# A change to a kernel

A Trainium2 kernel in raw Bass. Each change is traced through the code before it is run; then its result is given, and at the end why.

## The inputs

From the reference program:

~~~python
kernel_name = 'mk_decoder_postln_d2_seqx_r4_8d17c4'
~~~

The reference program's inputs, by name, type and shape:

~~~text
x: float32 [8, 256, 256]
ctx_768: float32 [8, 256, 192]
mask_BxS_bf1: bool [8, 256]
mask_BxS2_bf1: bool [8, 256]
L0_attn_in_proj_w: float32 [1024, 256]
L0_attn_conv_w: float32 [512, 1, 4]
L0_attn_conv_b: float32 [512]
L0_attn_x_proj_w: float32 [33, 512]
L0_attn_dt_proj_w: float32 [512, 1]
L0_attn_dt_proj_b: float32 [512]
L0_attn_A_log: float32 [512, 16]
L0_attn_D: float32 [512]
L0_attn_out_proj_w: float32 [256, 512]
L0_xattn_Wq: float32 [256, 512]
L0_xattn_Wk: float32 [192, 512]
L0_xattn_Wv: float32 [192, 512]
L0_xattn_Wo: float32 [512, 256]
L0_xattn_bo: float32 [256]
L0_ffn_gate_w: float32 [16, 256]
L0_ffn_w1: float32 [16, 256, 1024]
L0_ffn_w2: float32 [16, 1024, 256]
L1_attn_ln1_scale: float32 [256]
L1_attn_ln1_bias: float32 [256]
L1_attn_wq: float32 [256, 16, 16]
L1_attn_wk: float32 [256, 16, 16]
L1_attn_wv: float32 [256, 16, 16]
L1_attn_wo: float32 [16, 16, 256]
L1_attn_ln2_scale: float32 [256]
L1_attn_ln2_bias: float32 [256]
L1_attn_w1: float32 [256, 1024]
L1_attn_b1: float32 [1024]
L1_attn_w2: float32 [1024, 256]
L1_attn_b2: float32 [256]
L1_xattn_Wq: float32 [256, 128]
L1_xattn_Wk: float32 [192, 128]
L1_xattn_Wv: float32 [192, 256]
L1_xattn_W_film_in: float32 [256, 512]
L1_xattn_b_film_in: float32 [512]
L1_xattn_W_film_out: float32 [256, 512]
L1_xattn_b_film_out: float32 [512]
L1_xattn_g_norm_in: float32 [256]
L1_xattn_b_norm_in: float32 [256]
L1_xattn_g_norm_out: float32 [256]
L1_xattn_b_norm_out: float32 [256]
L1_xattn_g_ffn: float32 [256]
L1_xattn_b_ffn: float32 [256]
L1_xattn_W1: float32 [256, 1024]
L1_xattn_b1: float32 [1024]
L1_xattn_W2: float32 [1024, 256]
L1_xattn_b2: float32 [256]
L1_xattn_log_dt: float32 [256]
L1_xattn_A_re: float32 [256, 64]
L1_xattn_A_im: float32 [256, 64]
L1_xattn_C_re: float32 [256, 64]
L1_xattn_C_im: float32 [256, 64]
L1_xattn_D_skip: float32 [256]
L1_xattn_mod_gate: float32 []
L1_ffn_w_q: float32 [256, 2048]
L1_ffn_bn_gamma: float32 [2048]
L1_ffn_bn_beta: float32 [2048]
L1_ffn_keys: float32 [8, 64, 2, 128]
L1_ffn_down_embed: float32 [4096, 256]
L1_ffn_up_embed: float32 [4096, 256]
~~~

## The kernel

This version passes the check below. Parts that the changes do not touch are left out, as marked.

~~~python
from contextlib import ExitStack, contextmanager
import numpy as np
import concourse.bass as bass
from concourse import mybir
P = 128
B, S, D = 8, 256, 256
T = B * S
NT = T // P
KD = D // P
G4 = 512
F32 = mybir.dt.float32
BF16 = mybir.dt.bfloat16
I32 = mybir.dt.int32
# ... lines 14 to 20 left out
    def __init__(self, eng, sem):
        self.eng, self.sem, self.n, self.base = eng, sem, 0, 0
    def link(self, ins):
        self.n += 1
        ins.then_inc(self.sem, 1)
        self.eng.wait_ge(self.sem, self.base + self.n)
# ... lines 27 to 42 left out
    def __init__(self, nc, name):
        self.nc, self.name, self.ctx, self.dmas = nc, name, ExitStack(), 0
# ... lines 45 to 49 left out
    def sb(self, name, shape, dt=F32):
        return self.ctx.enter_context(self.nc.sbuf_tensor(f"{self.name}_{name}", shape, dt))
    def ps(self, name, shape, dt=F32):
        return self.ctx.enter_context(self.nc.psum_tensor(f"{self.name}_{name}", shape, dt))
    def sem(self, name):
        self.semaphores.append(self.nc.alloc_semaphore(f"{self.name}_{name}"))
        return self.semaphores[-1]
    def block(self):
        return self.nc.Block(f"{self.name}_block")
class Loads:
    def __init__(self, nc, name, pairs):
        self.pairs = list(pairs)
        self.loaded = nc.alloc_semaphore(f"{name}_in_place")
    def issue(self, sp):
        for dst, src in self.pairs:
            sp.dma_start(dst, src).then_inc(self.loaded, 16)
    def issue_one(self, sp, n):
        sp.dma_start(*self.pairs[n]).then_inc(self.loaded, 16)
    def wait(self, eng):
        eng.wait_ge(self.loaded, 16 * len(self.pairs))
class Inputs:
    def __init__(self, nc, name):
        self.nc, self.name, self.buffers, self.pairs = nc, name, ExitStack(), []
    def sb(self, name, shape, dt=F32):
        return self.buffers.enter_context(self.nc.sbuf_tensor(f"{self.name}_{name}", shape, dt, side="right"))
    def ready(self):
        self.loads = Loads(self.nc, f"{self.name}_inputs", self.pairs)
        return self
    def free(self):
        self.buffers.close()
EPS5, EPS6 = P, P + 1
# ... lines 81 to 84 left out
def stage_load(nc, io, X, XT, ident, with_x):
    loads = [(XT[:], io["xT"].rearrange("(k p) t -> p k t", p=P)), (ident[:], io["ident"])]
    loads = Loads(nc, "first", loads + ([load_tokens(io, X)] if with_x else []))
    with Stage(nc, "load") as st:
        with st.block() as block:
            @block.sync
            def _(sp):
                loads.issue(sp)
                loads.wait(sp)
# ... lines 94 to 97 left out
            def _(sp):
                sp.dma_start(out.rearrange("b (h p) d -> p (b h) d", p=P), X[:]).then_inc(stored, 16)
                sp.wait_ge(stored, 16)
# ... lines 101 to 104 left out
def products(nc, name, jobs, loads, dve_only=False, ahead=(), beside=None, evictor_needs=()):
    with Stage(nc, name) as st:
        BANKS = 8
# ... lines 108 to 120 left out
            def _(sp):
                for x in ahead:
                    x.issue(sp)
# ... lines 124 to 138 left out
                def _(pool):
                    beside.gpsimd(pool)
            @block.scalar
            def _(act):
                if beside:
                    beside.scalar(act)
                for n, (out, _, evacuate) in enumerate(jobs):
                    if not by_vector(n):
                        act.wait_ge(product_ready, n + 1)
                        evacuate(act, out, bank(n, out)).then_inc(even_read, 1)
            @block.vector
            def _(v):
                if beside:
                    beside.vector(v)
                for x in evictor_needs:
                    x.wait(v)
                for n, (out, _, evacuate) in enumerate(jobs):
                    if by_vector(n):
                        v.wait_ge(product_ready, n + 1)
                        evacuate(v, out, bank(n, out)).then_inc(odd_read, 1)
def copy_out(eng, out, product):
    if len(out.shape) == 3:
        product = product.rearrange("p (a b) -> p a b", a=out.shape[1])
# ... lines 162 to 164 left out
def finish_norm(nc, name, X, XT, ident, residual, total=None, base=None, out=None, also=None, eps=EPS5,
                scale=None, bias=None, needs=(), affine=None):
# ... lines 167 to 172 left out
        TP = st.ps("TP", [P, 2, 512])
        raw = st.sb("raw", [P, 2, 6])
        MV = st.sb("MV", [P, NT, 2])
        RS = st.sb("RS", [P, NT])
        stats_ready = st.sem("stats_ready")
        std_ready = st.sem("std_ready")
        residual_ready = st.sem("residual_ready")
        residual_read = st.sem("residual_read")
        normed = st.sem("normed")
        turned = st.sem("turned")
        turned_read = st.sem("turned_read")
        dve_chain = st.sem("dve_chain")
# ... lines 185 to 229 left out
                def _(pool):
                    ch = Chain(pool, pool_chain)
                    for x in needs:
                        x.wait(pool)
                    for t in range(NT):
                        pool.wait_ge(normed, t + 1)
                        ch.link(pool.tensor_tensor(out(t), out(t), affine[:, 0, :], ALU.mult))
                        pool.tensor_tensor(out(t), out(t), affine[:, 1, :], ALU.add)
# ... lines 238 to 254 left out
GT = 4
POOL_TILE = 1
class NormBeside:
    def __init__(self, nc, st, x, out, ident):
        self.x, self.out, self.ident = x, out, ident
        self.raw = st.sb("norm_raw", [P, NT, 6])
        self.MV = st.sb("norm_MV", [P, NT, 2])
        self.RS = st.sb("norm_RS", [P, NT])
        self.stats_ready = st.sem("norm_stats_ready")
        self.std_ready = st.sem("norm_std_ready")
        self.scale_ready = st.sem("norm_scale_ready")
        self.chain = st.sem("norm_chain")
# ... lines 267 to 269 left out
        ch = Chain(v, self.chain)
# ... lines 271 to 281 left out
    def gpsimd(self, pool):
        pool.wait_ge(self.scale_ready, 1)
        for t in range(1, NT, 2):
            self.apply(pool, t)
    def scalar(self, act):
# ... lines 287 to 293 stand in the diff
        MV = st.sb("MV", [P, NT, 2])
        RS = st.sb("RS", [P, NT])
        stats_ready = st.sem("stats_ready")
        std_ready = st.sem("std_ready")
        scale_ready = st.sem("scale_ready")
        normed_dve = st.sem("normed_dve")
        normed_pool = st.sem("normed_pool")
        turned = st.sem("turned")
        turned_read = st.sem("turned_read")
        dve_chain = st.sem("dve_chain")
        def apply(eng, t):
            return eng.tensor_scalar(out[:, t, :], x[:, t, :], MV[:, t, 0:1], RS[:, t:t + 1], ALU.subtract, ALU.mult)
        with st.block() as block:
            @block.sync
            def _(sp):
                if loads:
# ... lines 310 to 317 stand in the diff
                    for g in range(NT // GT):
                        sp.wait_ge(normed_dve, (g + 1) * (GT - 1))
                        sp.wait_ge(normed_pool, g + 1)
                        tiles = slice(g * GT, (g + 1) * GT)
                        sp.dma_start(tiles_out[:, tiles, :], out[:, tiles, :]).then_inc(stored, 16)
                    sp.wait_ge(stored, 16 * (NT // GT))
# ... lines 324 to 338 stand in the diff
                        for a in range(GT):
                            ins = v.bn_aggr(MV[:, g * GT + a, :], raw[:, g * GT + a, :])
                        ins.then_inc(stats_ready, 1)
                    if g:
                        tiles = slice((g - 1) * GT, g * GT)
                        v.wait_ge(std_ready, g)
                        v.reciprocal(RS[:, tiles], RS[:, tiles]).then_inc(scale_ready, 1)
                        v.wait_ge(scale_ready, g)
# ... lines 347 to 366 stand in the diff
                            pe.wait_ge(normed_pool, t // GT + 1)
                        else:
                            pe.wait_ge(normed_dve, t // GT * (GT - 1) + t % GT + (t % GT < POOL_TILE))
# ... lines 370 to 375 left out
            def _(act):
                if loads:
                    loads.wait(act)
                for g in range(NT // GT + 1):
# ... lines 380 to 383 left out
                    if g and XT is not None:
                        for t in range((g - 1) * GT, g * GT):
# ... lines 386 to 390 left out
                            else:
                                for k in range(KD):
                                    ins = act.activation(XT[:, k, tok], TP[:, t % 4, k * P:(k + 1) * P], ACT.Identity,
                                                         scale=scale[:, k:k + 1], bias=bias[:, k:k + 1])
                                ins.then_inc(turned_read, 1)
DI, DS, DC = 512, 16, 4
NCH = DI // P
# ... lines 398 to 403 stand in the diff
        WO = outer.enter_context(nc.sbuf_tensor("mamba_WO", [P, NCH, D], F32))
        with Stage(nc, "mamba") as st:
            DU = st.sb("DU", [P, NPASS, HALF])
            E = st.sb("E", [P, NPASS, HALF])
            BC = st.sb("BC", [P, T])
            CW = st.sb("CW", [P, NCH, DC])
            VEC = st.sb("VEC", [P, 4, NCH])
            AA = st.sb("AA", [P, NPASS, DS])
# ... lines 412 to 414 left out
            with Stage(nc, "mamba_in") as s2:
                W = s2.sb("W", [P, KD, 2 * DI])
# ... lines 417 to 424 left out
                loaded = s2.sem("loaded")
# ... lines 426 to 428 left out
                gated = s2.sem("gated")
                proj_ready = s2.sem("proj_ready")
                bc_read = s2.sem("bc_read")
                exp_ready = s2.sem("exp_ready")
# ... lines 433 to 438 stand in the diff
                    return buf[:, 2 * c + g // 2, (g % 2) * G4:(g % 2 + 1) * G4]
                with s2.block() as block:
# ... lines 441 to 447 stand in the diff
                        sp.dma_start(VEC[:], io["L0_attn_vec"]).then_inc(loaded, 16)
# ... lines 449 to 456 stand in the diff
                    NLOAD = 7 * 16
                    @block.tensor
                    def _(pe):
                        pe.wait_ge(w_loaded, 16)
                        def project(g):
# ... lines 462 to 467 left out
                            for dst, w, m in ((PP, WBC, 2 * DS), (DP, WD, P)):
                                for c in range(NCH):
# ... lines 470 to 475 stand in the diff
                                n = g * NCH + c
# ... lines 477 to 536 left out
            with Stage(nc, "scan") as s3:
                NROW = (T // G4) * DS
                NG = T // G4
                TB = G4 // P
                ON_ACT = TB - 1
# ... lines 542 to 546 left out
                CT = s3.sb("CT", [P, T // P, DS])
                YS = s3.sb("YS", [P, ON_ACT, DI])
# ... lines 549 to 551 left out
                YT = s3.ps("YT", [P, ON_ACT, DI])
                TP = s3.ps("TP", [P, SLOTS, DI])
# ... lines 554 to 560 left out
                turned = s3.sem("turned")
# ... lines 562 to 755 left out
    x.WK = x.sb("WK", [P, 2, INNER])
# ... lines 757 to 762 left out
        QT = st.sb("QT", [P, NIN, T])
        WO = st.sb("WO", [P, NIN, D])
# ... lines 765 to 787 left out
def attention(nc, ident, QT, KT, V, X, BO, out_loads):
    NU = B * NIN
    SCALE = float(DH) ** -0.5
    with Stage(nc, "attn") as st:
# ... lines 792 to 795 left out
        SM = st.sb("SM", [P, NU, 4])
        SC = st.ps("SC", [P, 2, 4, S])
        TP = st.ps("TP", [P, 2, 2, S])
# ... lines 799 to 804 left out
        turned = st.sem("turned")
# ... lines 806 to 809 left out
        dve_chain = st.sem("dve_chain")
# ... lines 811 to 877 left out
            def _(pool):
                out_loads.wait(pool)
                add_row(pool, X, BO)
                for m in range(NU):
                    pool.wait_ge(sum_ready, m + 1)
                    if m >= 2:
                        pool.wait_ge(turned, 2 * (m - 1))
                    pool.tensor_tensor(PN[:, m % 2], PR[:, m % 2], SM[:, m, :].rearrange("p (j o) -> p j o", o=1).to_broadcast([P, 4, S]),
                                       ALU.mult).then_inc(probs_ready, 1)
# ... lines 887 to 908 left out
NE, HID = 16, 1024
GPAD = 32
CAP = int(1.25 * T / NE)
SLOTS = NE * CAP
HC_ = CAP // 2
NHID = HID // P
NST = 64
LO = 16
NF = 2 * 2
MAGIC = 1.5 * 2 ** 23
TURN = 6.2831845
HI = S // LO
LB = P // HI
SINE_STEPS = (5, 7, 10)
class S4dTables:
    def __init__(self, keep, st, io):
        self.io = io
        self.UU = keep.sb("UU", [P, D, LO])
        self.VV = keep.sb("VV", [P, D, LO])
        self.U2 = st.sb("U2", [P, D, LO])
        self.TT = st.sb("TT", [P, D, LO])
# ... lines 930 to 936 left out
        self.loaded = st.sem("tables_loaded")
# ... lines 938 to 942 left out
        self.moduli_ready = st.sem("moduli_ready")
# ... lines 944 to 949 stand in the diff
        sp.dma_start(self.PAR[:], self.io["L1_xattn_s4d"]).then_inc(self.loaded, 16)
        sp.dma_start(self.COL[:], self.io["phases"]).then_inc(self.loaded, 16)
    def powers(self, act, out, x, func, step, bias=0.0):
        for l in range(LO):
# ... lines 954 to 975 left out
    def exponents(self, v):
        ch = self.small = Chain(v, self.small_chain)
# ... lines 978 to 983 left out
        W = self.W
# ... lines 985 to 996 left out
        ch = self.small
        th, s1, s2, s3, t4, t5, er, ei, nr, ni, a2, t11 = (self.W[:, i, :] for i in range(12))
# ... lines 999 to 1019 left out
    def gpsimd_program(self, pool):
        ch = Chain(pool, self.pool_chain)
# ... lines 1022 to 1030 left out
        for n, (x, modulus) in enumerate(((self.UU, self.HIGH), (self.U2, self.HIGH), (self.VV, self.LOW))):
            pool.wait_ge(self.sine_ready, n + 1)
            ch.link(pool.tensor_tensor(x[:], x[:], modulus[:], ALU.mult))
        pool.wait_ge(self.factor_ready, 1)
# ... lines 1035 to 1114 stand in the diff
        LS = st.sb("LS", [P, G4])
        TRI = st.sb("TRI", [P, 2, P])
        EI = st.sb("EI", [P, NE])
        TI = st.sb("TI", [P, NT])
        ZERO = tables.BOTH[:].rearrange("p x d l -> p (x d l)")[:, 0:SLOTS // P * D]
        MX = st.sb("MX", [P, NT, 8])
# ... lines 1121 to 1123 left out
        SM = st.sb("SM", [P, NT])
# ... lines 1125 to 1133 left out
        loaded = st.sem("loaded")
# ... lines 1135 to 1145 left out
        dve_chain = st.sem("dve_chain")
        def logits(t):
            return LP[:, t % (G4 // P), t // (G4 // P), 0:NE]
        with st.block() as block:
            @block.sync
            def _(sp):
                sp.dma_start(GW[:], io["L0_ffn_gateT"].rearrange("(k p) n -> p k n", p=P)).then_inc(loaded, 16)
                sp.dma_start(TRI[:], io["tri"]).then_inc(loaded, 16)
                sp.dma_start(EI[:], io["expert_numbers"]).then_inc(loaded, 16)
                sp.dma_start(TI[:], io["spill_rows"]).then_inc(loaded, 16)
                tables.load(sp)
                sp.wait_ge(zero_ready, 1)
                sp.dma_start(dispatch[0:SLOTS, :].rearrange("(p r) d -> p (r d)", p=P), ZERO).then_inc(zeroed, 16)
                first_loads.issue(sp)
# ... lines 1160 to 1174 left out
            def _(act):
                tables.steps_in_route(act)
                act.wait_ge(max_ready, 1)
                for t in range(NT):
                    ins = act.activation(EX[:, t, :], logits(t), ACT.Exp, bias=NM[:, t:t + 1], accum_out=SM[:, t:t + 1])
                ins.then_inc(exp_ready, 1)
                for n in range(3):
                    tables.phases(act, n)
# ... lines 1183 to 1227 left out
            def _(pool):
                pool.wait_ge(routed, 1)
                pool.wait_ge(zeroed, 16)
                for t in range(NT):
# ... lines 1232 to 1239 stand in the diff
        YS = st.sb("YS", [P, 2, KD, CAP])
# ... lines 1241 to 1248 stand in the diff
        turned = st.sem("turned")
        turned_read = st.sem("turned_read")
# ... lines 1251 to 1254 left out
        ys_copied = st.sem("ys_copied")
        y_turned = st.sem("y_turned")
        y_copied = st.sem("y_copied")
        with st.block() as block:
            @block.sync
            def _(sp):
# ... lines 1261 to 1263 left out
                for e in range(NE):
                    if e >= 2:
                        sp.wait_ge(y_ready, e - 1)
                    sp.dma_start(XE[:, e % 2], dispatch[e * CAP:(e + 1) * CAP, :].rearrange("(a p) d -> p a d", p=HC_)).then_inc(x_loaded[e % 2], 16)
                    if e >= 2:
                        sp.dma_start(W1[:, e % 2], io["L0_ffn_w1"][e].rearrange("(k p) n -> p k n", p=P)).then_inc(w_loaded[e % 2], 16)
                        sp.dma_start(W2[:, e % 2], io["L0_ffn_w2"][e].rearrange("(k p) n -> p k n", p=P)).then_inc(w_loaded[e % 2], 16)
# ... lines 1271 to 1279 stand in the diff
                    pe.wait_ge(x_loaded[e % 2], 16 * (e // 2 + 1))
                    if e:
                        pe.wait_ge(turned_read, e)
# ... lines 1283 to 1287 left out
                def turn_back(e):
                    pe.wait_ge(ys_copied, e + 1)
                    if e:
                        pe.wait_ge(y_copied, e)
                    for a in range(2):
# ... lines 1293 to 1298 stand in the diff
                        pe.wait_ge(w_loaded[e % 2], 32 * (e // 2))
                    else:
                        first_loads.wait(pe)
                    pe.wait_ge(turned_read, e + 1)
                    for q in range(NHID // 2):
# ... lines 1304 to 1306 left out
                        for a in range(2):
                            c = 2 * q + a
                            for k in range(KD):
                                ins = pe.matmul(HP[:, q, a * CAP:(a + 1) * CAP], W1[:, e % 2, k, c * P:(c + 1) * P], XET[:, e % 2, k, :],
                                                start=(k == 0), stop=(k == KD - 1))
                        ins.then_inc(hid_ready, 1)
                    if e + 1 < NE:
# ... lines 1314 to 1326 stand in the diff
            def relu_out(e, q):
                return HT[:, e % 2, 2 * q:2 * q + 2, :], HP[:, q, 0:2 * CAP].rearrange("p (a n) -> p a n", a=2)
            @block.scalar
            def _(act):
                for e in range(NE):
# ... lines 1332 to 1336 left out
                        act.activation(out, hid, ACT.Relu).then_inc(relu_act, 1)
# ... lines 1338 to 1344 stand in the diff
                def take(e):
                    v.wait_ge(turned, e + 1)
                    if e >= 2:
                        v.wait_ge(hid_ready, 4 * (e - 1))
                    v.tensor_copy(XET[:, e % 2].rearrange("p k n -> p (k n)"), TP[:, 0:KD * CAP]).then_inc(turned_read, 1)
                def answers_out(e):
                    v.wait_ge(y_turned, e + 1)
# ... lines 1352 to 1357 stand in the diff
                        v.wait_ge(hid_ready, 4 * e + q + 1)
# ... lines 1359 to 1362 left out
                    if e + 1 < NE:
# ... lines 1364 to 1369 stand in the diff
                tables.gpsimd_program(pool)
LH, LD = 16, 16
LPAD = 32
LC = LH * LPAD // P
# ... lines 1374 to 1381 left out
def mlp(nc, name, XT, W1, B1, HT, func, loads, base, B2, ahead):
    with Stage(nc, name) as st:
        ring = st.ps("ring", [P, 8, G4])
        ready = st.sem("ready")
        read = st.sem("read")
        steps = [(g, c) for g in range(T // G4) for c in range(NHID)]
        with st.block() as block:
# ... lines 1389 to 1399 left out
            def _(sp):
                ahead.issue(sp)
            @block.gpsimd
            def _(pool):
                loads.wait(pool)
                add_row(pool, base, B2)
            @block.scalar
            def _(act):
                loads.wait(act)
                for n, (g, c) in enumerate(steps):
                    act.wait_ge(ready, n + 1)
                    act.activation(HT[:, c, g * G4:(g + 1) * G4], ring[:, n % 8, :], func, bias=B1[:, 0, c:c + 1]).then_inc(read, 1)
def mlp_product(HT, W2):
    def product(pe, t, out):
        for c in range(NHID):
# ... lines 1415 to 1420 stand in the diff
        WO = st.sb("WO", [P, KD, D])
        X1 = st.sb("X1", [P, NT, D])
        W2 = st.sb("W2", [P, NHID, D])
        B2 = st.sb("B2", [P, D])
        W1 = st.sb("W1", [P, KD, HID])
# ... lines 1426 to 1428 left out
        with Stage(nc, "pg") as s1:
            QT = s1.sb("QT", [P, LC, T])
            KT = s1.sb("KT", [P, LC, T])
            VA = s1.sb("VA", [P, NT, LH, 2 * LD])
            WQ = s1.sb("WQ", [P, KD, LC * P])
            WK = s1.sb("WK", [P, KD, LC * P])
# ... lines 1435 to 1447 stand in the diff
                    pool.memset(VA[:].rearrange("p t h d -> p (t h) d")[:, :, LD:2 * LD], 1.0)
            jobs = []
            for g in range(T // G4):
                tok = slice(g * G4, (g + 1) * G4)
                for W, OUT, phi in ((WQ, QT, phi_out), (WK, KT, phi_or_zero(KEPS))):
                    for c in range(LC):
                        jobs.append((OUT[:, c, tok], [(W[:, k, c * P:(c + 1) * P], XT[:, k, tok]) for k in range(KD)], phi))
            def value_out(v, out, product):
# ... lines 1456 to 1461 stand in the diff
        def out_product(pe, t, out):
            for k in range(KD):
                ins = pe.matmul(out, XT[:, k, t * P:(t + 1) * P], WO[:, k, :], start=(k == 0), stop=(k == KD - 1))
            return ins
        with Stage(nc, "ph") as s1:
            HT = s1.sb("HT", [P, NHID, T])
            with Stage(nc, "pi") as s2:
                YT = s2.sb("YT", [P, KD, T])
# ... lines 1470 to 1477 left out
        TP = st.ps("TP", [P, 4, 512])
        turned = st.sem("turned")
        read = st.sem("read")
        with st.block() as block:
            @block.tensor
            def _(pe):
                for t in range(NT):
                    if t >= 4:
                        pe.wait_ge(read, t - 3)
                    for k in range(KD):
                        ins = pe.transpose(TP[:, t % 4, k * P:(k + 1) * P], Y[:, t, k * P:(k + 1) * P], ident[:, 0:P])
                    ins.then_inc(turned, 1)
            @block.scalar
            def _(act):
                for t in range(NT):
                    act.wait_ge(turned, t + 1)
                    act.activation(YT[:, :, t * P:(t + 1) * P], TP[:, t % 4, 0:D].rearrange("p (k n) -> p k n", k=KD), ACT.Copy).then_inc(read, 1)
# ... lines 1495 to 1503 left out
        TP = st.ps("TP", [P, 2, 512])
# ... lines 1505 to 1510 left out
        turned = st.sem("turned")
        normed = st.sem("normed")
        dve_chain = st.sem("dve_chain")
# ... lines 1514 to 1572 left out
            def _(pool):
                for m in range(NU):
                    pool.wait_ge(rest_copied, m + 1)
                    corners = A[:, m % 2, HALF:LHC, 0:3:2, :]
                    tri = MASK[:, 0, :].rearrange("p (h a q) -> p h a q", h=1, a=1).to_broadcast([P, LHC - HALF, 2, P])
                    pool.tensor_tensor(corners, corners, tri, ALU.mult).then_inc(rest_masked, 1)
# ... lines 1579 to 1617 left out
            HT = s1.sb("HT", [P, NHID, T])
            W1 = s1.sb("W1", [P, KD, HID])
            B1 = s1.sb("B1", [P, 1, NHID])
            W2 = s1.sb("W2", [P, NHID, D])
            B2 = s1.sb("B2", [P, D])
            LN = s1.sb("LN", [P, 2, KD])
# ... lines 1624 to 1639 left out
    x.WK = x.sb("WK", [P, 2, P])
# ... lines 1641 to 1647 left out
        QT = st.sb("QT", [P, T])
# ... lines 1649 to 1661 left out
        CT, WQ, WK, WV, M8 = inputs.CT, inputs.WQ, inputs.WK, inputs.WV, inputs.M8
# ... lines 1663 to 1673 left out
                def _(v):
                    v.tensor_scalar(TM[:], M8[:, 0, :], 1.0 / XH, None, ALU.mult)
                    v.tensor_scalar(MB[:], M8[:, 1, :], -MASKED, MASKED, ALU.mult, ALU.add)
# ... lines 1677 to 1687 left out
        TP = st.ps("TP", [P, 2, 2, D])
# ... lines 1689 to 1700 left out
        scale_ready = st.sem("scale_ready")
        turned = st.sem("turned")
        turned_read = st.sem("turned_read")
        pooled = st.sem("pooled")
        pooled_read = st.sem("pooled_read")
        dve_chain = st.sem("dve_chain")
# ... lines 1707 to 1755 left out
            def _(sp):
                conv_loads.issue(sp)
# ... lines 1758 to 1869 left out
        dve_chain = st.sem("dve_chain")
# ... lines 1871 to 1971 left out
        I32_ = st.sb("I32", [P, 2, NT, PK], U32)
        RAW = st.sb("RAW", [P, 4, 6])
        MV = st.sb("MV", [P, NC_, 2])
# ... lines 1975 to 1979 left out
        var_ready = st.sem("var_ready")
        std_ready = st.sem("std_ready")
# ... lines 1982 to 1986 left out
        dve_chain = st.sem("dve_chain")
        with st.block() as block:
            @block.sync
            def _(sp):
                expert_loads.issue(sp)
# ... lines 1992 to 2052 left out
            def _(pool):
                for c in range(NC_):
                    pool.wait_ge(sims_read, c + 1)
                    pool.tensor_copy(IV[:, :, c, :], I32_[:, c % 2]).then_inc(index_kept, 1)
def peer_experts(nc, io, X, XT, ident, SV, IV, DOWN, UP, expert_loads):
    NB = T // BLK
# ... lines 2059 to 2091 left out
        loaded = st.sem("loaded")
# ... lines 2093 to 2107 left out
        dve_chain = st.sem("dve_chain")
        with st.block() as block:
            @block.sync
            def _(sp):
                sp.dma_start(IOTA[:], io["key_numbers"]).then_inc(loaded, 16)
                sp.dma_start(RANKS[:], io["rank_numbers"]).then_inc(loaded, 16)
# ... lines 2114 to 2294 left out
FIRST_INPUTS = {stage_xattn: xattn_inputs, stage_s4d: topk_inputs, stage_peer: sides_inputs}
# ... lines 2296 to 2299 left out
            def _(sp):
                inputs.loads.issue(sp)
def build(nc, io, out, stages=None):
    with nc.sbuf_tensor("X", [P, NT, D], F32) as X, nc.sbuf_tensor("XT", [P, KD, T], F32) as XT, \
            nc.sbuf_tensor("ident", [P, NI], F32) as ident, ExitStack() as until_peer:
# ... lines 2305 to 2311 stand in the diff
                until_peer.close()
            if inputs is None and stage in FIRST_INPUTS:
                inputs = FIRST_INPUTS[stage](nc, io)
                issue_inputs(nc, inputs)
            inputs = stage(nc, io, X, XT, ident, KF, inputs)
# ... lines 2317 to 2329 left out
    io = {}
# ... lines 2331 to 2374 left out
        io[n] = np.tile(a[m].reshape(1, T).view(np.uint8), (P, 1))
# ... lines 2376 to 2387 left out
    tiles = (NK, 2, J2, D)
# ... lines 2389 to 2398 left out
    io = {name: nc.dram_tensor(f"in_{name}", a.shape, mybir.dt.from_np(a.dtype), kind="ExternalInput").ap()
          for name, a in arrays.items()}
# ... lines 2401 to 2404 left out
~~~

## The check

Each version is built for the chip and then run in the instruction-level simulator with its race detector on. The run must end, and the outputs must be finite and agree with the reference within bounds. A version can fail by a data race, a semaphore race, a deadlock, NaN or inf, wrong values, a read of memory that it has not written, or a refusal by the build. The simulator fills memory that was never written with NaN and refuses most reads of bytes that still belong to an earlier tile.

## Change 1, to the kernel above

~~~diff
--- before.py
+++ after.py
@@ -287,7 +287,7 @@
         act.wait_ge(self.stats_ready, 1)
         act.activation(self.RS[:], self.MV[:, :, 1], ACT.Sqrt, bias=self.ident[:, EPS5:EPS5 + 1]).then_inc(self.std_ready, 1)
 def norm_only(nc, name, x, out, XT, ident, base=None, eps=EPS5, scale=None, bias=None, loads=None, ahead=(),
-              beside=None, store=None):
+              store=None):
     with Stage(nc, name) as st:
         TP = st.ps("TP", [P, 4, 512])
         raw = st.sb("raw", [P, NT, 6])
@@ -310,8 +310,6 @@
                     loads.issue(sp)
                 for a in ahead:
                     a.issue(sp)
-                if beside:
-                    beside.move(sp)
                 if store:
                     result, stored = store
                     tiles_out = result.rearrange("b (h p) d -> p (b h) d", p=P)
@@ -324,15 +322,11 @@
             @block.vector
             def _(v):
                 ch = Chain(v, dve_chain)
-                if beside:
-                    beside.copy_kernel(v)
                 for g in range(NT // GT + 1):
                     if g < NT // GT:
                         tiles = slice(g * GT, (g + 1) * GT)
                         if base is not None:
                             ch.link(v.tensor_tensor(x[:, tiles, :], x[:, tiles, :], base[:, tiles, :], ALU.add))
-                        if beside:
-                            ch.link(beside.add_answers(v, x, g))
                         for a in range(GT):
                             ins = v.bn_stats(raw[:, g * GT + a, :], x[:, g * GT + a, :])
                         ch.link(ins)
@@ -347,20 +341,13 @@
                         for t in range((g - 1) * GT, g * GT):
                             if t % GT != POOL_TILE:
                                 apply(v, t).then_inc(normed_dve, 1)
-                if beside:
-                    beside.copy_transform(v)
             @block.gpsimd
             def _(pool):
-                if beside:
-                    beside.gather(pool)
                 for t in range(POOL_TILE, NT, GT):
                     pool.wait_ge(scale_ready, t // GT + 1)
                     apply(pool, t).then_inc(normed_pool, 1)
             @block.tensor
             def _(pe):
-                if beside:
-                    beside.kernel_products(pe)
-                    beside.transform(pe)
                 if XT is not None:
                     for t in range(NT):
                         if t % GT == POOL_TILE:
@@ -398,6 +385,9 @@
 HALF = T // 2
 NPASS = NCH * 2
 BF16_ONE = 0x3F80
+def first_group(io, XT, g):
+    tok = slice(g * G4, (g + 1) * G4)
+    return XT[:, :, tok], io["xT"].rearrange("(k p) t -> p k t", p=P)[:, :, tok]
 def stage_mamba(nc, io, X, XT, ident, KF, inputs):
     with ExitStack() as outer:
         U = outer.enter_context(nc.sbuf_tensor("mamba_U", [P, NPASS, HALF], F32))
@@ -433,6 +423,8 @@
                 a_exp = s2.sem("a_exp")
                 dve_chain = s2.sem("dve_chain")
                 w_loaded = s2.sem("w_loaded")
+                wo_loaded = s2.sem("wo_loaded")
+                xt_loaded = [s2.sem(f"xt_loaded{g}") for g in range(T // G4)]
                 x_load = Loads(nc, "x", [load_tokens(io, X)])
                 NG = T // G4
                 def group(buf, c, g):
@@ -441,7 +433,8 @@
                     @block.sync
                     def _(sp):
                         sp.dma_start(W[:], io["L0_attn_in_projT"].rearrange("(k p) n -> p k n", p=P)).then_inc(w_loaded, 16)
-                        sp.dma_start(WO[:], io["L0_attn_out_projT"].rearrange("(k p) n -> p k n", p=P)).then_inc(loaded, 16)
+                        sp.dma_start(*first_group(io, XT, 0)).then_inc(xt_loaded[0], 16)
+                        sp.dma_start(ident[:], io["ident"]).then_inc(loaded, 16)
                         sp.dma_start(WD[:], io["L0_attn_x_delta"].rearrange("(k p) n -> p k n", p=P)).then_inc(loaded, 16)
                         sp.dma_start(WBC[:], io["L0_attn_x_bc"].rearrange("(k p) n -> p k n", p=P)).then_inc(loaded, 16)
                         sp.dma_start(CW[:], io["L0_attn_conv_w"].rearrange("(k p) o n -> p k (o n)", p=P)).then_inc(loaded, 16)
@@ -449,8 +442,12 @@
                         for h in range(2):
                             sp.dma_start(AA[:].rearrange("p (c h) s -> p h c s", h=2)[:, h],
                                          io["L0_attn_A_log"].rearrange("(k p) s -> p k s", p=P)).then_inc(loaded, 16)
+                        for g in range(1, NG):
+                            sp.dma_start(*first_group(io, XT, g)).then_inc(xt_loaded[g], 16)
+                        sp.dma_start(WO[:], io["L0_attn_out_projT"].rearrange("(k p) n -> p k n", p=P)).then_inc(wo_loaded, 16)
                         x_load.issue(sp)
                         x_load.wait(sp)
+                        sp.wait_ge(wo_loaded, 16)
                         for g in range(NG):
                             sp.wait_ge(bc_read, g + 1)
                             sp.dma_start(brows[:, g * G4:(g + 1) * G4], BC[0:DS, g * G4:(g + 1) * G4]).then_inc(rows_written, 16)
@@ -470,6 +467,7 @@
                                     ins = pe.matmul(dst[0:m, :], w[:, c, :], group(U, c, g), start=(c == 0), stop=(c == NCH - 1))
                             ins.then_inc(proj_ready, 1)
                         for g in range(NG):
+                            pe.wait_ge(xt_loaded[g], 16)
                             for c in range(NCH):
                                 if c == 2 and g:
                                     project(g - 1)
@@ -944,6 +942,7 @@
         self.fraction_ready = st.sem("fraction_ready")
         self.sine_ready = st.sem("sine_ready")
         self.factor_ready = st.sem("factor_ready")
+        self.factors_ready = st.sem("factors_ready")
         self.pool_chain = st.sem("tables_pool_chain")
         self.small_chain = st.sem("tables_small_chain")
     def load(self, sp):
@@ -1035,80 +1034,27 @@
         er, ei = self.W[:, 6, :], self.W[:, 7, :]
         pool.tensor_tensor(self.UU[:], self.UU[:], wide(er), ALU.mult)
         ch.link(pool.tensor_tensor(self.U2[:], self.U2[:], wide(ei), ALU.mult))
-        pool.tensor_tensor(self.UU[:], self.UU[:], self.U2[:], ALU.add)
-class Combine:
-    BANKS = 4
-    DB = 512 // LO
-    def __init__(self, nc, st, io, tables, answers, FROM, WT, GA, KF):
-        self.tables, self.answers, self.FROM, self.WT, self.GA, self.KF = tables, answers, FROM, WT, GA, KF
-        self.WK = st.sb("WK", [P, LO // LB, NF, P])
-        self.KA = st.sb("KA", [HI, LO, D])
-        self.KB = st.sb("KB", [P, LO // LB, D])
-        self.KP = st.ps("KP", [P, self.BANKS, 512])
-        self.loads = Loads(nc, "dft_kernel", [(self.WK[:], io["dft_kernel"])])
-        self.gathered = [st.sem(f"gathered{g}") for g in range(NT // GT)]
-        self.k_ready = st.sem("k_ready")
-        self.k_copied = st.sem("k_copied")
-        self.k_moved = st.sem("k_moved")
-        self.kf_ready = st.sem("kf_ready")
-    def gather(self, pool):
-        for t in range(NT):
-            pool.indirect_dma_start(out=self.GA[:, t, :], out_offset=None, in_=self.answers,
-                                    in_offset=bass.IndirectOffsetOnAxis(ap=self.FROM[:, t:t + 1], axis=0)).then_inc(self.gathered[t // GT], 16)
-    def add_answers(self, v, x, g):
-        v.wait_ge(self.gathered[g], 16 * GT)
-        for t in range(g * GT, (g + 1) * GT):
-            ins = v.scalar_tensor_tensor(x[:, t, :], self.GA[:, t, :], self.WT[:, t:t + 1], x[:, t, :], ALU.mult, ALU.add)
-        return ins
-    def move(self, sp):
-        self.loads.issue(sp)
-        sp.wait_ge(self.k_copied, D // self.DB)
-        for l in range(LO):
-            sp.dma_start(self.KB[l % LB * HI:(l % LB + 1) * HI, l // LB, :], self.KA[:, l, :]).then_inc(self.k_moved, 16)
-    def kernel_products(self, pe):
-        for d in range(D):
-            n, i = divmod(d, self.DB)
-            if i == 0 and n >= self.BANKS:
-                pe.wait_ge(self.k_copied, n - self.BANKS + 1)
-            ins = pe.matmul(self.KP[0:HI, n % self.BANKS, i * LO:(i + 1) * LO], self.tables.UU[:, d, :], self.tables.VV[:, d, :], start=True, stop=True)
-            if i == self.DB - 1:
-                ins.then_inc(self.k_ready, 1)
-    def transform(self, pe):
-        pe.wait_ge(self.k_copied, D // self.DB)
-        self.loads.wait(pe)
-        pe.wait_ge(self.k_moved, 16 * LO)
-        for q in range(NF):
-            for i in range(LO // LB):
-                ins = pe.matmul(self.KP[:, q, 0:D], self.WK[:, i, q, :], self.KB[:, i, :], start=(i == 0), stop=(i == LO // LB - 1))
-            ins.then_inc(self.kf_ready, 1)
-    def copy_kernel(self, v):
-        for n in range(D // self.DB):
-            v.wait_ge(self.k_ready, n + 1)
-            v.tensor_scalar(self.KA[:, :, n * self.DB:(n + 1) * self.DB].rearrange("p l d -> p d l"),
-                            self.KP[0:HI, n % self.BANKS, :].rearrange("p (d l) -> p d l", l=LO), 2.0, None, ALU.mult).then_inc(self.k_copied, 1)
-    def copy_transform(self, v):
-        for q in range(NF):
-            v.wait_ge(self.kf_ready, q + 1)
-            v.tensor_copy(self.KF[:, q, :], self.KP[:, q, 0:D])
+        pool.tensor_tensor(self.UU[:], self.UU[:], self.U2[:], ALU.add).then_inc(self.factors_ready, 1)
+class MoeRest(Inputs):
+    def __init__(self, nc):
+        super().__init__(nc, "rest")
+        self.FROM = self.sb("FROM", [P, NT], I32)
+        self.WT = self.sb("WT", [P, NT])
+        self.answers = nc.dram_tensor("moe_answers", (SLOTS, D), F32).ap()
+        self.kernel = nc.dram_tensor("s4_kernel", (LO, HI, D), F32).ap()
 def stage_moe(nc, io, X, XT, ident, KF, inputs):
     dispatch = nc.dram_tensor("moe_dispatch", (SLOTS + T, D), F32).ap()
-    answers = nc.dram_tensor("moe_answers", (SLOTS, D), F32).ap()
+    rest = MoeRest(nc)
     with Stage(nc, "moe") as st:
         TO = st.sb("TO", [P, NT], I32)
-        FROM = st.sb("FROM", [P, NT], I32)
-        WT = st.sb("WT", [P, NT])
         W1 = st.sb("W1", [P, 2, KD, HID])
         W2 = st.sb("W2", [P, 2, NHID, D])
         first_loads = Loads(nc, "first_experts", [(W[:, e], io[n][e].rearrange("(k p) n -> p k n", p=P)) for e in range(2)
                                                   for W, n in ((W1, "L0_ffn_w1"), (W2, "L0_ffn_w2"))])
-        with Stage(nc, "s4") as keep:
-            with Stage(nc, "s4t") as s1:
-                tables = S4dTables(keep, s1, io)
-                moe_route(nc, io, X, XT, ident, TO, FROM, WT, dispatch, first_loads, tables)
-                moe_experts(nc, io, ident, dispatch, answers, tables, W1, W2, first_loads)
-            GA = keep.sb("GA", [P, NT, D])
-            with Stage(nc, "combine") as s1:
-                norm_only(nc, "moenorm", X, X, None, ident, beside=Combine(nc, s1, io, tables, answers, FROM, WT, GA, KF))
+        tables = S4dTables(st, st, io)
+        moe_route(nc, io, X, XT, ident, TO, rest.FROM, rest.WT, dispatch, first_loads, tables)
+        moe_experts(nc, io, ident, dispatch, rest.answers, rest.kernel, tables, W1, W2, first_loads)
+    return rest
 def moe_route(nc, io, X, XT, ident, TO, FROM, WT, dispatch, first_loads, tables):
     with Stage(nc, "route") as st:
         GW = st.sb("GW", [P, KD, GPAD])
@@ -1232,8 +1178,15 @@
                     pool.indirect_dma_start(out=dispatch, out_offset=bass.IndirectOffsetOnAxis(ap=TO[:, t:t + 1], axis=0),
                                             in_=X[:, t, :], in_offset=None).then_inc(sent, 16)
                 pool.wait_ge(sent, 16 * NT)
-def moe_experts(nc, io, ident, dispatch, answers, tables, W1, W2, first_loads):
+def moe_experts(nc, io, ident, dispatch, answers, kernel, tables, W1, W2, first_loads):
+    TILES = 4
+    PAIR = 2
+    KN = P // TILES
+    KI = KN // PAIR
+    CHUNKS = D // P
+    FIRST_CHUNK = NE - CHUNKS
     with Stage(nc, "experts") as st:
+        KA = tables.TT[:].rearrange("p d l -> p (d l)")[:, 0:CHUNKS * PAIR * LO * KI].rearrange("p (n a l i) -> p n a l i", n=CHUNKS, a=PAIR, l=LO)
         XE = st.sb("XE", [HC_, 2, 2, D])
         XET = st.sb("XET", [P, 2, KD, CAP])
         HT = st.sb("HT", [P, 2, NHID, CAP])
@@ -1241,8 +1194,12 @@
         YE = st.sb("YE", [HC_, 2, 2, D])
         TP = st.ps("TP", [P, 512])
         HP = st.ps("HP", [P, 4, 512])
-        YT = st.ps("YT", [P, 2, 512])
+        YT = st.ps("YT", [P, 512])
         YP = st.ps("YP", [HC_, 2, D])
+        KP = st.ps("KP", [P, 512])
+        kernel_ready = st.sem("kernel_ready")
+        kernel_copied = st.sem("kernel_copied")
+        kernel_stored = st.sem("kernel_stored")
         w_loaded = [st.sem(f"w_loaded{i}") for i in range(2)]
         x_loaded = [st.sem(f"x_loaded{i}") for i in range(2)]
         stored = [st.sem(f"stored{i}") for i in range(2)]
@@ -1271,9 +1228,16 @@
                     if e >= 2:
                         store(e - 2)
                 store(NE - 2)
+                for n in range(CHUNKS):
+                    sp.wait_ge(kernel_copied, n + 1)
+                    for j in range(TILES):
+                        for a in range(PAIR):
+                            r, d = j * KN + a * HI, n * P + j * KN + a * KI
+                            sp.dma_start(kernel[:, :, d:d + KI].rearrange("l h d -> h l d"), KA[r:r + HI, n, a]).then_inc(kernel_stored, 16)
                 store(NE - 1)
                 for i in range(2):
                     sp.wait_ge(stored[i], 16 * (NE // 2))
+                sp.wait_ge(kernel_stored, 16 * TILES * PAIR * CHUNKS)
             @block.tensor
             def _(pe):
                 def turn(e):
@@ -1293,6 +1257,16 @@
                         for k in range(KD):
                             ins = pe.transpose(YP[:, a, k * P:(k + 1) * P], YS[:, e % 2, k, a * HC_:(a + 1) * HC_], ident[:, 0:P])
                     ins.then_inc(y_turned, 1)
+                def kernel_products(n):
+                    pe.wait_ge(tables.factors_ready, 1)
+                    if n:
+                        pe.wait_ge(kernel_copied, n)
+                    for i in range(KI):
+                        for j in range(TILES):
+                            d = slice(n * P + j * KN + i * PAIR, n * P + j * KN + (i + 1) * PAIR)
+                            ins = pe.matmul(KP[j * KN:(j + 1) * KN, i * PAIR * LO:(i + 1) * PAIR * LO], tables.UU[:, d, :].rearrange("p a h -> p (a h)"),
+                                            tables.VV[:, d, :].rearrange("p a l -> p (a l)"), start=True, stop=True)
+                    ins.then_inc(kernel_ready, 1)
                 turn(0)
                 for e in range(NE):
                     if e >= 2:
@@ -1314,13 +1288,15 @@
                         turn(e + 1)
                     if e:
                         turn_back(e - 1)
+                    if e >= FIRST_CHUNK:
+                        kernel_products(e - FIRST_CHUNK)
                     pe.wait_ge(relu_act, 2 * (e + 1))
                     pe.wait_ge(relu_dve, 2 * (e + 1))
-                    if e >= 2:
-                        pe.wait_ge(ys_copied, e - 1)
+                    if e:
+                        pe.wait_ge(ys_copied, e)
                     for k in range(KD):
                         for c in range(NHID):
-                            ins = pe.matmul(YT[:, e % 2, k * CAP:(k + 1) * CAP], W2[:, e % 2, c, k * P:(k + 1) * P], HT[:, e % 2, c, :],
+                            ins = pe.matmul(YT[:, k * CAP:(k + 1) * CAP], W2[:, e % 2, c, k * P:(k + 1) * P], HT[:, e % 2, c, :],
                                             start=(c == 0), stop=(c == NHID - 1))
                     ins.then_inc(y_ready, 1)
                 turn_back(NE - 1)
@@ -1338,7 +1314,7 @@
                     act.wait_ge(y_ready, e + 1)
                     if e >= 2:
                         act.wait_ge(y_turned, e - 1)
-                    act.activation(YS[:, e % 2].rearrange("p k n -> p (k n)"), YT[:, e % 2, 0:KD * CAP], ACT.Copy).then_inc(ys_copied, 1)
+                    act.activation(YS[:, e % 2].rearrange("p k n -> p (k n)"), YT[:, 0:KD * CAP], ACT.Copy).then_inc(ys_copied, 1)
                     tables.scalar_step(act, e + 1)
             @block.vector
             def _(v):
@@ -1352,6 +1328,9 @@
                     if e >= 2:
                         v.wait_ge(stored[e % 2], 16 * (e // 2))
                     v.tensor_copy(YE[:, e % 2], YP[:]).then_inc(y_copied, 1)
+                def kernel_out(n):
+                    v.wait_ge(kernel_ready, n + 1)
+                    v.tensor_scalar(KA[:, n].rearrange("p a l i -> p i a l"), KP[:].rearrange("p (i a l) -> p i a l", a=PAIR, l=LO), 2.0, None, ALU.mult).then_inc(kernel_copied, 1)
                 take(0)
                 for e in range(NE):
                     for q in (1, 3):
@@ -1364,6 +1343,8 @@
                         take(e + 1)
                     if e:
                         answers_out(e - 1)
+                    if e >= FIRST_CHUNK:
+                        kernel_out(e - FIRST_CHUNK)
                 answers_out(NE - 1)
             @block.gpsimd
             def _(pool):
@@ -1415,6 +1396,87 @@
             ins = pe.matmul(out, HT[:, c, t * P:(t + 1) * P], W2[:, c, :], start=(c == 0), stop=(c == NHID - 1))
         return ins
     return product
+def combine_norms(nc, name, X, X1, XT, ident, GA, rest, scale, bias, loads, ahead):
+    NG = NT // GT
+    with Stage(nc, name) as st:
+        TP = st.ps("TP", [P, 4, 512])
+        raw = st.sb("raw", [P, NT, 6])
+        MV = st.sb("MV", [P, NT, 2])
+        RS = st.sb("RS", [P, 2, NT])
+        NB = st.sb("NB", [P, NT])
+        gathered = [st.sem(f"gathered{g}") for g in range(NG)]
+        var_ready = st.sem("var_ready")
+        std_ready = st.sem("std_ready")
+        scale_ready = st.sem("scale_ready")
+        bias_ready = st.sem("bias_ready")
+        normed = st.sem("normed")
+        turned = st.sem("turned")
+        turned_read = st.sem("turned_read")
+        dve_chain = st.sem("dve_chain")
+        with st.block() as block:
+            @block.gpsimd
+            def _(pool):
+                for t in range(NT):
+                    pool.indirect_dma_start(out=GA[:, t, :], out_offset=None, in_=rest.answers,
+                                            in_offset=bass.IndirectOffsetOnAxis(ap=rest.FROM[:, t:t + 1], axis=0)).then_inc(gathered[t // GT], 16)
+            @block.sync
+            def _(sp):
+                loads.issue(sp)
+                for a in ahead:
+                    a.issue(sp)
+            @block.vector
+            def _(v):
+                ch = Chain(v, dve_chain)
+                for g in range(NG + 1):
+                    if g < NG:
+                        tiles = slice(g * GT, (g + 1) * GT)
+                        v.wait_ge(gathered[g], 16 * GT)
+                        for t in range(g * GT, (g + 1) * GT):
+                            ins = v.scalar_tensor_tensor(X[:, t, :], GA[:, t, :], rest.WT[:, t:t + 1], X[:, t, :], ALU.mult, ALU.add)
+                        ch.link(ins)
+                        for t in range(g * GT, (g + 1) * GT):
+                            ins = v.bn_stats(raw[:, t, :], X[:, t, :])
+                        ch.link(ins)
+                        for t in range(g * GT, (g + 1) * GT):
+                            ins = v.bn_aggr(MV[:, t, :], raw[:, t, :])
+                        ch.link(ins)
+                        v.tensor_scalar(RS[:, 0, tiles], MV[:, tiles, 1], 1.0, 1e-5, ALU.mult, ALU.add)
+                        v.tensor_scalar(RS[:, 1, tiles], MV[:, tiles, 1], 1.0 + 1e-6, 1e-11, ALU.mult, ALU.add).then_inc(var_ready, 1)
+                    if g:
+                        tiles = slice((g - 1) * GT, g * GT)
+                        v.wait_ge(std_ready, g)
+                        v.reciprocal(RS[:, :, tiles], RS[:, :, tiles]).then_inc(scale_ready, 1)
+                        v.wait_ge(scale_ready, g)
+                        for t in range((g - 1) * GT, g * GT):
+                            v.tensor_scalar(X1[:, t, :], X[:, t, :], MV[:, t, 0:1], RS[:, 1, t:t + 1], ALU.subtract, ALU.mult).then_inc(normed, 1)
+                        v.scalar_tensor_tensor(NB[:, tiles], MV[:, tiles, 0], -1.0, RS[:, 0, tiles], ALU.mult, ALU.mult).then_inc(bias_ready, 1)
+            @block.tensor
+            def _(pe):
+                for t in range(NT):
+                    pe.wait_ge(normed, t + 1)
+                    if t >= 4:
+                        pe.wait_ge(turned_read, t - 3)
+                    for k in range(KD):
+                        ins = pe.transpose(TP[:, t % 4, k * P:(k + 1) * P], X1[:, t, k * P:(k + 1) * P], ident[:, 0:P])
+                    ins.then_inc(turned, 1)
+            @block.scalar
+            def _(act):
+                loads.wait(act)
+                for g in range(NG + 1):
+                    if g < NG:
+                        tiles = slice(g * GT, (g + 1) * GT)
+                        act.wait_ge(var_ready, g + 1)
+                        act.activation(RS[:, :, tiles], RS[:, :, tiles], ACT.Sqrt).then_inc(std_ready, 1)
+                    if g:
+                        for t in range((g - 1) * GT, g * GT):
+                            act.wait_ge(turned, t + 1)
+                            for k in range(KD):
+                                ins = act.activation(XT[:, k, t * P:(t + 1) * P], TP[:, t % 4, k * P:(k + 1) * P], ACT.Identity,
+                                                     scale=scale[:, k:k + 1], bias=bias[:, k:k + 1])
+                            ins.then_inc(turned_read, 1)
+                        act.wait_ge(bias_ready, g)
+                        for t in range((g - 1) * GT, g * GT):
+                            act.activation(X[:, t, :], X[:, t, :], ACT.Identity, scale=RS[:, 0, t:t + 1], bias=NB[:, t:t + 1])
 def stage_performer(nc, io, X, XT, ident, KF, inputs):
     with Stage(nc, "pf") as st:
         LN = st.sb("LN", [P, 4, KD])
@@ -1435,13 +1497,18 @@
             WV = s1.sb("WV", [P, KD, D])
             MASK = s1.sb("MASK", [P, 3, P])
             KEPS = s1.sb("KEPS", [P, 1])
+            WK_ = s1.sb("WK_", [P, LO // LB, NF, P])
+            KB = s1.sb("KB", [P, LO // LB, D])
             loads = Loads(nc, "pfproj", [(WQ[:], io["L1_attn_wq"].rearrange("(k p) n -> p k n", p=P)),
                      (WK[:], io["L1_attn_wk"].rearrange("(k p) n -> p k n", p=P)),
                      (WV[:], io["L1_attn_wv"].rearrange("(k p) n -> p k n", p=P)),
                      (WO[:], io["L1_attn_wo"].rearrange("(k p) n -> p k n", p=P)),
-                     (MASK[:], io["causal"]), (KEPS[:], io["L1_attn_key_eps"])])
-            norm_only(nc, "pfln1", X, X1, XT, ident, eps=EPS6, scale=LN[:, 0, :], bias=LN[:, 1, :],
-                      loads=Loads(nc, "pfln1", [(LN[:], io["L1_attn_ln"])]), ahead=[loads])
+                     (MASK[:], io["causal"]), (KEPS[:], io["L1_attn_key_eps"]), (WK_[:], io["dft_kernel"])] +
+                     [(KB[l * HI:(l + 1) * HI], inputs.kernel[l::LB].rearrange("i h d -> h i d")) for l in range(LB)])
+            GA = QT[:].rearrange("p c t -> p (c t)")[:, 0:NT * D].rearrange("p (t d) -> p t d", d=D)
+            combine_norms(nc, "pfln1", X, X1, XT, ident, GA, inputs, scale=LN[:, 0, :], bias=LN[:, 1, :],
+                          loads=Loads(nc, "pfln1", [(LN[:], io["L1_attn_ln"])]), ahead=[loads])
+            inputs.free()
             with s1.block() as block:
                 @block.gpsimd
                 def _(pool):
@@ -1456,6 +1523,10 @@
                 return v.tensor_copy(out, product.rearrange("p (h d) -> p h d", h=LH))
             for t in range(NT):
                 jobs.append((VA[:, t, :, 0:LD], [(XT[:, k, t * P:(t + 1) * P], WV[:, k, :]) for k in range(KD)], value_out))
+            def by_channel(v, out, product):
+                return v.tensor_copy(out.rearrange("p (m i a) -> p m a i", i=LO, a=2), product.rearrange("p (m a i) -> p m a i", i=LO, a=2))
+            for q in range(NF):
+                jobs.append((KF[:, q, :], [(WK_[:, i, q, :], KB[:, i, :]) for i in range(LO // LB)], by_channel))
             products(nc, "pfproj", jobs, loads, dve_only=True, ahead=[mlp_loads], evictor_needs=[loads])
             performer_core(nc, ident, QT, KT, VA, MASK, X1)
             turn_tiles(nc, "pfturn", X1, XT, ident)
@@ -2305,7 +2376,8 @@
         KF = until_peer.enter_context(nc.sbuf_tensor("KF", [P, NF, D], F32))
         stored = nc.alloc_semaphore("stored")
         stages = STAGES if stages is None else stages
-        stage_load(nc, io, X, XT, ident, with_x=stage_mamba not in stages)
+        if stage_mamba not in stages:
+            stage_load(nc, io, X, XT, ident, with_x=True)
         inputs = None
         for stage in stages:
             if stage is stage_peer:
~~~

### Trace

1. The diff in order.
   - `norm_only` loses `beside` and its hooks.
   - Mamba: `first_group`, `wo_loaded` and four `xt_loaded` semaphores are added. `ident` replaces `WO` under `loaded`, and the PE gains a wait per group.
   - S4 tables: `factors_ready` is added. `Combine` is removed and `MoeRest` is added (right-side FROM and WT, DRAM answers and kernel). `tables` now lives in the moe stage.
   - Experts: `KA` over `TT`, `YT` cut to one bank, `KP` added, three kernel semaphores, 16 kernel stores, and `kernel_products` and `kernel_out` at e = 14 and 15.
   - Performer: `combine_norms`, `WK_`, `KB`, `GA` over `QT`, and four KF jobs.
   - Build: `stage_load` runs only without mamba.

2. Mamba counts. `NLOAD = 7 * 16` stays. The increments on `loaded` are now ident, WD, WBC, CW, VEC and two AA, which is seven. WO has its own semaphore, and `sp.wait_ge(wo_loaded, 16)` stands inside the block. The use of WO for the output product comes in a later block.

3. Is XT read before its group arrives? The token slices are 512 wide. At g = 0 the PE waits `xt_loaded[0]`, and at g = 3 it waits `xt_loaded[3]`, each before that group's matmuls. `project(g - 1)` reads U, WBC and WD rather than XT. One DMA feeds each semaphore, so 16 means landed. Whether any engine reads ident inside mamba_in stands in left-out lines; the `loaded` total includes it.

4. Removal of `beside`. The producers (`k_ready`, `k_copied`, `k_moved`, `kf_ready`, `gathered`) and their waits all sat in `Combine`, so no printed wait is orphaned. KF loses its writer there and regains one in the `by_channel` jobs (step 11).

5. PSUM in experts. TP takes 1 bank, HP 4, YT 1, YP 2·256·4 = 2048 B or 1, and KP 1, which totals 8. YT uses 2·160 = 320 of 512 columns. Can the PE overwrite YT while ACT copies it? At e the PE waits `ys_copied >= e`, so the copy of e-1 is finished. `turn_back(e - 1)` already demanded the same value, so no new cycle arises.

6. Kernel matmuls. KN = 32, KI = 16, LO = 16. For n = 0, j = 1, i = 0 the channels are 32 and 33, and the output is `KP[32:64, 0:32]`. For i = 15 the columns are 480:512. The operands are [128, 32] each, and the start partitions 0/32/64/96 are the column-tile positions that the Trainium skill's TensorE page allows. Four column tiles share one bank, but all have the same full row tile. The skill's PSUM page lets column tiles share a bank and puts the clear per bank and quadrant. Every group is one matmul with start and stop, so a cleared bit loses nothing. All 128 × 512 elements are written before DVE reads.

7. Are UU and VV final? `pe.wait_ge(tables.factors_ready, 1)` follows the last add on UU. VV's modulus product was linked by the pool chain before that. Does the producer depend on a later expert step? The pool program waits `sine_ready` up to 3, and `SINE_STEPS = (5, 7, 10)` suggests that the last sine comes at step 10, near e = 9. The body of `scalar_step` is left out. Expert 14 lies well after that.

8. KA over TT needs 2·2·16·16 = 1024 of 4096 elements. `kernel_out` waits `kernel_ready`, hence `factors_ready`, hence every earlier pool instruction that could read TT. The modulus reads on pool are linked too. ZERO over BOTH was read by a DMA that pool awaited with `zeroed` in the route block.

9. Deadlock walk at the end. PE at e = 14 does turn_back(13) and products(0). DVE then does answers_out(13) and kernel_out(0), making `kernel_copied` 1. PE at e = 15 waits `kernel_copied >= 1`, which DVE reached in its e = 14 trip. DVE at e = 15 does answers_out(14), whose `stored[0] >= 112` needs store(12), issued in the loop. kernel_out(1) makes 2. SP does store(14), waits 1 and 2, issues 16 DMAs, then does store(15). answers_out(15) needs `stored[1] >= 112`, reached by store(13). The final wait 16·4·2·2 = 256 matches the 16 DMAs. No cycle is found.

10. Values of the kernel. Partition r = 32j + 16a + h with column block (i, a, l) is the diagonal for channel n·128 + 32j + 2i + a. `KA[r:r + HI, n, a]` is [h, l, i], stored at position n·128 + 32j + 16a + i. The destination view is [h, l, d], 16×16×16, so the shapes agree. The loader takes `kernel[l::LB]` with LB = 8, so rows l and l+8 go to KB[16l + h, i]. The old move used the same placement, `l % LB`, `l // LB`.

11. `by_channel` maps product (m, a, i), with m = 8, onto KF channel 32m + 2i + a, which inverts the storage order exactly. WK_ is [P, 2, 4, 128] and KB is [P, 2, 256], so each job is two matmuls into a 256-column output. Both operands are in `loads`, and the count follows `len(self.pairs)`. The kernel DRAM bytes are complete, since SP waited 256 before the experts block ended. `bank(n, out)` is left out, but `value_out` splits a flat product of the same size.

12. `combine_norms` algebra. The second norm on y = (x-m)/sqrt(v+1e-5) with eps 1e-6 gives (x-m)/sqrt(v(1+1e-6)+1e-11), which is RS row 1. Row 0 and NB = -m·RS0 restore X for the residual. ACT writes X[:, t] only after `turned` (hence `normed`) and `bias_ready`, so DVE has finished with it. RS slices for different g are disjoint.

13. Handshake trips. DVE g = 0 gives var_ready 1 and ACT gives std_ready 1. DVE g = 1 first gives var_ready 2, then waits std_ready 1 and norms tiles 0-3. ACT g = 1 does sqrt(1), then the turns. PE at t = 4 waits turned_read 1. At g = 4 only the second halves run. Each gathered semaphore waits 64 for four DMAs, a full total, so early engine increments do not matter. TP slots t % 4 are separate banks guarded by `turned_read`.

14. GA takes 16·256 = 4096 of QT's 8192 elements. The ahead loads write WQ, WK and others, never QT, and products write QT in a later block. FROM and WT are written in route and live on the right side until `inputs.free()`, after the last gather has been awaited by DVE.

15. Space in pg grows by 4096 + 2048 B. The printed tensors come to about 186 KiB, and `performer_core` adds buffers that are partly left out (A alone seems near 12 KiB). The total cannot be formed, so some risk of a refusal remains. In moe the large tables were live together with W1 and W2 before, so growth is small.

16. Weighing. No certain fault was found. The riskiest new access is the `KA` write over `TT`, closed by `pe.wait_ge(tables.factors_ready, 1)` and `v.wait_ge(kernel_ready, n + 1)`. The residual risks are space in pg and the unseen mamba readers of ident. The forecast is a pass.

Verdict before the run: it passes the check (chance of passing: 82 in 100).

### Result

The version passed the check. It also gave the right result on a Trainium2 chip.

## Why change 1 passed

A near version read memory that it had not written, or went out of bounds:

~~~text
RuntimeError: Attempt to read data for psum tensor experts_KP (id: 23) accessed memory that's potentially conflicting with
  - xproj_ring (line 53, 
~~~

From that version to this one (the hunks that bear on the fault; 3 others are left out):

~~~diff
--- before.py
+++ after.py
@@ -1259,8 +1262,9 @@
                     if n:
                         pe.wait_ge(kernel_copied, n)
-                    for i in range(KN):
+                    for i in range(KI):
                         for j in range(TILES):
-                            d = n * P + j * KN + i
-                            ins = pe.matmul(KP[j * KN:j * KN + HI, i * LO:(i + 1) * LO], tables.UU[:, d, :], tables.VV[:, d, :], start=True, stop=True)
+                            d = slice(n * P + j * KN + i * PAIR, n * P + j * KN + (i + 1) * PAIR)
+                            ins = pe.matmul(KP[j * KN:(j + 1) * KN, i * PAIR * LO:(i + 1) * PAIR * LO], tables.UU[:, d, :].rearrange("p a h -> p (a h)"),
+                                            tables.VV[:, d, :].rearrange("p a l -> p (a l)"), start=True, stop=True)
                     ins.then_inc(kernel_ready, 1)
                 turn(0)
@@ -1327,5 +1331,5 @@
                 def kernel_out(n):
                     v.wait_ge(kernel_ready, n + 1)
-                    v.tensor_scalar(KA[:, n].rearrange("p l d -> p d l"), KP[:].rearrange("p (d l) -> p d l", l=LO), 2.0, None, ALU.mult).then_inc(kernel_copied, 1)
+                    v.tensor_scalar(KA[:, n].rearrange("p a l i -> p i a l"), KP[:].rearrange("p (i a l) -> p i a l", a=PAIR, l=LO), 2.0, None, ALU.mult).then_inc(kernel_copied, 1)
                 take(0)
                 for e in range(NE):
~~~

The place most easily broken is the full-bank read in `kernel_out`: `KP[:]` takes all 128 partitions and 512 columns, so the PE must write every one of them first. Here each matmul writes `KP[j * KN:(j + 1) * KN, ...]`, 32 partitions by 32 columns. Four values of j cover partitions 0 to 127, and 16 values of i cover columns 0 to 511. `ins.then_inc(kernel_ready, 1)` on the last matmul and `v.wait_ge(kernel_ready, n + 1)` order the read after all of them.

The near version wrote `KP[j * KN:j * KN + HI, ...]`, only 16 partitions of each 32. Partitions 16-31, 48-63, 80-95 and 112-127 were never written as `experts_KP`, while `kernel_out` still read `KP[:]`. The message names exactly that tensor and the earlier `xproj_ring` whose bytes lay there; that the reader was `kernel_out` is likely, since the message is cut, but it is the only printed read of `KP`. Pairing two channels per matmul fills the idle half. The cross-channel blocks that this also computes are finite, and the later stores pick only the matching ones.

The rule, that most reads may not touch bytes still belonging to an earlier tile, comes from the stated check and the message.

The trace in hindsight. The forecast was right. Step 6 decided it: it ran the slices `KP[32:64, 0:32]` and 480:512 and found that "All 128 × 512 elements are written before DVE reads". That is precisely what the near version lacked. Step 16 ranked the `KA` write over `TT` as riskiest, although the near run points at the `KP` coverage of step 6. Steps 3, 7, 8, 11 and 15 leaned on left-out lines: the mamba readers of `ident`, the body of `scalar_step`, the readers of `TT`, `bank(n, out)` and the buffers of `performer_core`. The pass settles the space doubt in pg, since the build went through, and the chip's right result supports the value mapping of steps 10 and 11.

To carry over. When small matmuls are packed into one PSUM tile and evacuated by a single whole-tile read, multiply out the partitions and columns that the matmuls write and compare them with the read, especially where the output height is less than the 32-partition column-tile pitch.
